# A change to a kernel

A Trainium2 kernel in raw Bass. Each change is traced through the code before it is run; then its result is given, and at the end why.

## The inputs

From the reference program:

~~~python
kernel_name = 'mk_macaron_d1_jaxref_r4_499d14'
~~~

The reference program's inputs, by name, type and shape:

~~~text
L0_attn_x: float32 [16, 512, 256]
L0_attn_norm_w: float32 [256]
L0_attn_norm_b: float32 [256]
L0_attn_Win: float32 [256, 1024]
L0_attn_conv_w: float32 [512, 1, 4]
L0_attn_conv_b: float32 [512]
L0_attn_dt_w: float32 [512, 512]
L0_attn_dt_b: float32 [512]
L0_attn_A_log: float32 [512, 64]
L0_attn_D: float32 [512]
L0_attn_Bp: float32 [512, 64]
L0_attn_Cp: float32 [512, 64]
L0_attn_Wout: float32 [512, 256]
L0_ffn_kernel: float32 [256, 256]
L0_ffn_bias: float32 [256]
L0_ffn_a: float32 [256, 16]
L0_ffn_b: float32 [16, 256]
~~~

## The kernel

This version passes the check below. Parts that the changes do not touch are left out, as marked.

~~~python
from contextlib import ExitStack
import concourse.bass as bass
from concourse import mybir
P = 128
NB, T, DM = 16, 512, 256
DI, DS, DC = 512, 64, 4
RANK = 16
EPS = 1e-5
QMAX = 7.0
ROUND = 12582912.0
KM, KI, NJ = DM // P, DI // P, T // P
HP = P // 2
GS = 4
NBLK = DS // GS
GN = NBLK * KI
HALF = GN // 2
START = 48
DAR, HR = 2, 4
PAIR = NJ // 2
fp32 = mybir.dt.float32
# ... lines 21 to 42 stand in the diff
    with nc.Block() as block:
        @block.sync
        def _(sp):
            for s in counters:
                sp.sem_inc(s, START)
def tools(nc, ctx, counters=None):
    def sb(name, shape, dt=fp32):
        return ctx.enter_context(nc.sbuf_tensor(name, shape, dt))
    def pb(name, shape, dt=fp32):
        return ctx.enter_context(nc.psum_tensor(name, shape, dt))
    def sem(name):
        s = ctx.enter_context(nc.semaphore(name))
        if counters is not None:
            counters.append(s)
        return s
# ... lines 58 to 88 left out
                    sp.dma_start(c["Wout"][side:side + HP, tile, :], w["Wout"][ch:ch + HP, :]).then_inc(k_big, 16)
# ... lines 90 to 106 left out
            nc.tensor.matmul(pm[0:1, 0:P], mx[:, :], c["ident"][:, :], start=True, stop=True).then_inc(k_row, 1)
# ... lines 108 to 134 left out
            link(nc.vector.scalar_tensor_tensor(out=c["Wf"][:, :, :], in0=pab[:, :, :], scalar=0.5, in1=wq[:, :, :],
                                                op0=ALU.mult, op1=ALU.add))
            dve.wait_ge(k_small, 11 * 16)
            link(nc.vector.tensor_scalar(c["bias"][:, :], biasr[:, :], 0.5, None, ALU.mult))
            link(nc.vector.tensor_copy(c["ones"][:, :], one[:, :]))
# ... lines 140 to 146 left out
                nc.vector.tensor_scalar(c["diagD"][:, k, :], c["ident"][:, :], c["D"][:, k:k + 1], None, ALU.mult).then_inc(k_d, 1)
def mean_of(nc, act, tag, root, x, junk, mean, seq):
    act.wait_ge(root, at(seq))
    for j in range(NJ):
        last = nc.scalar.activation(junk[:, j, :], x[:, j, :], ACT.Copy, scale=-1.0 / DM, accum_out=mean[:, j:j + 1])
    last.then_inc(tag, 1)
def squares_of(nc, act, tag, x, junk, mean, var, seq):
    act.wait_ge(tag, at(2 * seq + 1))
    for j in range(NJ):
        last = nc.scalar.activation(junk[:, j, :], x[:, j, :], ACT.Square, bias=mean[:, j:j + 1], accum_out=var[:, j:j + 1])
# ... lines 157 to 166 left out
def normalize(nc, act, flip, x, out, rs, bias, done, seq):
    act.wait_ge(flip, at(2 * seq + 2))
    for j in range(NJ):
        last = nc.scalar.activation(out[:, j, :], x[:, j, :], ACT.Identity, scale=rs[:, j:j + 1], bias=bias[:, j:j + 1])
    last.then_inc(done, 1)
def layers(nc, sb, pb, sem, counters, c, dram):
    X, X1, XA = sb("X", [P, NJ, DM]), sb("X1", [P, NJ, DM]), sb("XA", [P, NJ, DM])
    X2 = sb("X2", [P, NJ, DM])
    XN, XNT = sb("XN", [P, NJ, DM]), sb("XNT", [P, KM, T])
    junk = sb("junk", [P, NJ, DM], mybir.dt.bfloat16)
    norms = sb("norms", [P, 4, 5, NJ])
# ... lines 178 to 194 stand in the diff
    (ln1, root1, flip1, n1), (ln2, root2, flip2, n2), (ln3, root3, flip3, n3), (lnc, rootc, flipc, nc_done) = (
        [sem(f"{what}{i}") for what in ("ln", "root", "flip", "n")] for i in ("1", "2", "3", "c"))
# ... lines 197 to 210 stand in the diff
    def tokens_of(d, b):
        return dram[d][bass.ds(b, 1)].rearrange("o (j p) d -> p (o j) d", p=P)
    def ffns(b):
        return min(b + 2, NB) if isinstance(b, int) else b + 2
# ... lines 215 to 223 left out
    begin(nc, counters)
    with nc.Block() as block:
        @block.sync
# ... lines 227 to 236 stand in the diff
                sp.dma_start(ZL[:, k % 2, :], tile_of("z", b, k)).then_inc(z_in[k % 2], 16)
            def load_du(b, k):
# ... lines 239 to 262 stand in the diff
                        load_du(b, n - 2)
# ... lines 264 to 292 stand in the diff
        def _(act):
            def take_xs(q, m):
                act.wait_ge(mm_x, at(KI * q + m + 1))
                act.wait_ge(conv, at(KI * q + m - 1))
                nc.scalar.activation(xs[:, m % 2, DC - 1:], pP[:, :], ACT.Copy).then_inc(xs_out, 1)
# ... lines 298 to 304 stand in the diff
            def silu_z(q, m):
                act.wait_ge(mm_z, at(KI * q + m + 1))
                act.wait_ge(z_st[m % 2], at(16 * (2 * q + m // 2)))
                nc.scalar.activation(zo[:, m % 2, :], pP[:, :], ACT.Silu).then_inc(z_done, 1)
            def softplus(q, m):
# ... lines 310 to 313 left out
                act.wait_ge(exp_done, at(n))
                nc.scalar.activation(absv[:, :], v, ACT.Abs, bias=c["dt_b"][:, m:m + 1]).then_inc(abs_done, 1)
                nc.scalar.activation(relu[:, :], v, ACT.Relu, bias=c["dt_b"][:, m:m + 1]).then_inc(relu_done, 1)
# ... lines 317 to 343 stand in the diff
                    if proj and n in when["xs"]:
                        take_xs(q, when["xs"].index(n))
                    if proj and n in when["u"]:
# ... lines 347 to 355 left out
                    if close and n == when["norm c"][1]:
                        squares_of(nc, act, lnc, X2, junk, normc[0], normc[1], c_)
                    if close and n == when["norm c"][2]:
# ... lines 359 to 364 stand in the diff
                        act.wait_ge(tc, at(2 * c_ + i + 1))
                        nc.scalar.activation(XNT[:, :, i * PAIR * P:(i + 1) * PAIR * P], pA[:, :, :], ACT.Copy).then_inc(tc_out, 1)
                    if proj and n in when["z"]:
# ... lines 368 to 372 left out
                    if ffn and n == when["norm 1"][0]:
                        act.wait_ge(x_in, at(16 * a + 16))
                        act.wait_ge(n1, at(a))
                        mean_of(nc, act, ln1, root1, X, junk, norm1[0], a)
                    if ffn and n == when["norm 1"][1]:
                        squares_of(nc, act, ln1, X, junk, norm1[0], norm1[1], a)
# ... lines 379 to 395 stand in the diff
                        nc.scalar.activation(XNT[:, :, i * PAIR * P:(i + 1) * PAIR * P], pA[:, :, :], ACT.Copy).then_inc(t1_out, 1)
                    if ffn and n in when["x1"]:
# ... lines 398 to 417 left out
                        squares_of(nc, act, ln3, XA, junk, norm3[0], norm3[1], a)
                    if ffn and n == when["norm 3"][2]:
# ... lines 420 to 425 stand in the diff
                        act.wait_ge(t2, at(2 * a + i + 1))
                        for k_ in range(KM):
                            last = nc.scalar.activation(hT[:, k_, i * PAIR * P:(i + 1) * PAIR * P], pA[:, k_, :], ACT.Identity,
                                                        scale=c["norm_w"][:, k_:k_ + 1], bias=c["norm_b"][:, k_:k_ + 1])
# ... lines 430 to 433 left out
        def _(dve):
            def gate(b, k):
                dve.wait_ge(summed, at(GN * b + HALF * (k // 2) + HALF))
                dve.wait_ge(z_in[k % 2], at(16 * (2 * b + k // 2 + 1)))
                dve.wait_ge(y_mm, at(2 * b))
# ... lines 439 to 476 stand in the diff
                    if ffn and n in when["norm 2"]:
                        invert(nc, dve, root2, flip2, norm2[2], norm2[3], a)
# ... lines 479 to 496 stand in the diff
                    if close and n in turns["norm c"]:
                        shift_of(nc, pool, flipc, normc[0], normc[3], normc[4], c_)
                    if ffn and n in turns["norm 1"]:
                        shift_of(nc, pool, flip1, norm1[0], norm1[3], norm1[4], a)
                    if ffn and n in turns["norm 2"]:
                        shift_of(nc, pool, flip2, norm2[0], norm2[3], norm2[4], a)
                    if ffn and n in turns["norm 3"]:
                        shift_of(nc, pool, flip3, norm3[0], norm3[3], norm3[4], a)
                    if proj and n in when["dt"]:
                        m = when["dt"].index(n)
                        s = KI * q + m
                        pool.wait_ge(soft1, at(s + 1))
                        pool.wait_ge(ln_done, at(s + 1))
                        nc.gpsimd.tensor_tensor(lnv[:, :], lnv[:, :], ev1[:, :], ALU.subtract).then_inc(soft2, 1)
                        pool.wait_ge(soft2, at(s + 1))
                        pool.wait_ge(relu_done, at(s + 1))
# ... lines 513 to 519 stand in the diff
                        nc.gpsimd.tensor_tensor(X1[:, :, :], X1[:, :, :], XA[:, :, :], ALU.add).then_inc(r_done, 1)
            steps(pool, step)
        @block.tensor
        def _(pe):
            def project(q, m, col, done):
                for k in range(KM):
# ... lines 526 to 541 stand in the diff
                        last = nc.tensor.transpose(pA[:, k, j * P:(j + 1) * P], XN[:, i * PAIR + j, k * P:(k + 1) * P], c["ident"][:, :])
# ... lines 543 to 658 stand in the diff
        c = {n: sb("w_" + n, s) for n, s in (
            ("ident", [P, P]), ("taps", [P, KI, DC, P]), ("diagD", [P, KI, P]), ("negA", [P, KI, DS]), ("Wf", [P, KM, DM]), ("bias", [1, DM]), ("ones", [1, P]),
# ... lines 661 to 664 left out
        with ExitStack() as own:
            counters = []
            sb, pb, sem = tools(nc, own, counters)
# ... lines 668 to 683 left out
~~~

## The check

Each version is built for the chip and then run in the instruction-level simulator with its race detector on. The run must end, and the outputs must be finite and agree with the reference within bounds. A version can fail by a data race, a semaphore race, a deadlock, NaN or inf, wrong values, a read of memory that it has not written, or a refusal by the build. The simulator fills memory that was never written with NaN and refuses most reads of bytes that still belong to an earlier tile.

## Change 1, to the kernel above

~~~diff
--- before.py
+++ after.py
@@ -21,22 +21,20 @@
 ALU = mybir.AluOpType
 ACT = mybir.ActivationFunctionType
 AX = mybir.AxisListType
-SPS = {"load r": (2,), "load x": (3,), "store B, C": (28,), "store dt": (32, 39, 44, 50), "store z": (33, 40, 45, 51),
-       "load z": (28, 29, 36, 37), "store out": (33,), "store r": (54,)}
-ACTS = {"xs": (4, 6, 16, 18), "u": (8, 12, 20, 22), "B, C": (25,), "dt": (27, 34, 39, 45), "z": (31, 37, 42, 48),
-        "norm c": (15, 16, 18, 22), "norm 1": (5, 7, 9, 29), "norm 2": (44, 46, 47, 51), "norm 3": (52, 53, 54, 58),
-        "turn c": (24, 26), "turn 1": (35, 37), "turn 3": (60, 63), "x2": (10, 14), "out": (30, 32), "x1": (40, 43),
-        "log": (28, 35, 40, 46)}
-DVES = {"norm c": (19,), "norm 1": (14,), "norm 2": (48,), "norm 3": (55,), "soft": (29, 36, 41, 47)}
-POOLS = {"dt": (30, 37, 42, 48), "r": (52,)}
-PES = {"xs": (0, 2, 12, 14), "conv": (4, 8, 16, 18), "B, C": (21,), "dt": (23, 30, 35, 41), "z": (27, 33, 38, 44),
-       "y": (6, 10), "turn c": (20, 22), "ffn c": (26, 28), "turn 1": (31, 33), "ffn 1": (36, 39), "turn 3": (56, 59)}
-SPS0 = SPS | {"store z": (60, 61, 62, 63), "load x": (0,), "store r": (24,)}
-ACTS0 = ACTS | {"z": (46, 47, 48, 49), "norm 1": (5, 5, 5, 6), "turn 1": (9, 11), "norm 2": (15, 15, 15, 17),
-                "norm 3": (19, 19, 19, 21), "turn 3": (50, 51), "x1": (13, 14), "log": (27, 34, 39, 45)}
-DVES0 = DVES | {"norm 1": (5,), "norm 2": (19,), "norm 3": (22,)}
-POOLS0 = POOLS | {"r": (20,)}
-PES0 = PES | {"z": (42, 43, 44, 45), "turn 1": (5, 7), "ffn 1": (9, 11), "turn 3": (46, 47)}
+SPS = {"load x": (0,), "load r": (2,), "store B": (25,), "store C": (28,), "store dt": (33, 38, 45, 52), "store z": (33, 40, 47, 54),
+       "store u": (37, 44, 51, 57), "load z": (28, 29, 36, 37), "store out": (49,), "store r": (50,)}
+ACTS = {"xs": (2, 4, 12, 14), "u": (7, 10, 17, 20), "B": (23,), "C": (26,), "dt": (29, 34, 41, 48), "log": (30, 35, 42, 49),
+        "z": (31, 38, 45, 52), "turn u": (36, 43, 50, 56), "keep u": (57, 59), "x2": (11, 15),
+        "norm 1": (2, 3, 4, 8), "norm c": (16, 19, 21, 24), "norm 2": (33, 39, 40, 44), "norm 3": (47, 51, 52, 55),
+        "turn 1": (18, 21), "x1": (27, 32), "turn c": (35, 37), "out": (42, 46), "turn 3": (58, 60)}
+DVES = {"norm 1": (4,), "norm c": (21,), "norm 2": (40,), "norm 3": (52,), "soft": (30, 35, 42, 49)}
+POOLS = {"dt": (30, 35, 42, 49), "r": (44,)}
+PES = {"xs": (0, 2, 10, 12), "conv": (4, 7, 14, 17), "B": (20,), "C": (23,), "dt": (26, 31, 38, 45), "z": (29, 36, 43, 50),
+       "turn u": (34, 41, 48, 53), "y": (6, 11), "turn 1": (16, 19), "ffn 1": (22, 28), "turn c": (33, 35), "ffn c": (37, 42),
+       "turn 3": (56, 58)}
+PARTS = {"conv": 2, "B": 2, "C": 2, "dt": 2}
+LATER = {"y": ((6, 9), (11, 13)), "ffn 1": ((22, 25), (28, 30)), "ffn c": ((37, 40), (42, 44))}
+EL = P * T
 def at(n):
     return START + n
 def begin(nc, counters):
@@ -178,17 +176,17 @@
     norm1, norm2, norm3, normc = ([norms[:, i, what, :] for what in range(5)] for i in range(4))
     hT, U = sb("hT", [P, KM, T]), sb("U", [P, KI, T])
     xs = sb("xs", [P, 2, DC - 1 + T])
-    zo, BC = sb("zo", [P, 2, T]), sb("BC", [P, T])
-    absv, ev, lnv, ev1, relu = (sb(n, [P, T]) for n in ("absv", "ev", "lnv", "ev1", "relu"))
-    dto, duo = sb("dto", [P, T]), sb("duo", [P, T])
-    DT, DU, ZL = sb("DT", [P, KI, T]), sb("DU", [P, 2, T]), sb("ZL", [P, 2, T])
+    zo, Co = sb("zo", [P, 2, T]), sb("Co", [DS, T])
+    absv, lnv, ev1, relu = (sb(n, [P, T]) for n in ("absv", "lnv", "ev1", "relu"))
+    dto, duo, uto = sb("dto", [P, T]), sb("duo", [P, T]), sb("uto", [P, T])
+    DT, UT, ZL = sb("DT", [P, KI, T]), sb("UT", [P, KI, T]), sb("ZL", [P, 2, T])
     U2 = sb("U2", [P, 2, T])
-    Bb, Cb = sb("Bb", [P, 2, GS, T]), sb("Cb", [P, 2, GS, T])
+    Bd, Cb = sb("Bd", [P, 2, 2, T]), sb("Cb", [P, 2, GS, T])
+    BT, blank = sb("BT", [P, NJ, DS]), sb("blank", [P, T])
     dA, H = sb("dA", [P, DAR, GS, T]), sb("H", [P, HR, GS, T])
     YG = sb("YG", [P, KI, T])
     Y = [pb(f"Y{k}", [P, T]) for k in range(2)]
-    pDU = pb("pDU", [P, 2, T])
-    pUB = pb("pUB", [P, 2, T])
+    pUB = pb("pUB", [P, 2, 2 * T])
     pP = pb("pP", [P, T])
     pA = pb("pA", [P, 2, DM])
     x_in, x1_done, r_done, r_st, h_out = sem("x_in"), sem("x1_done"), sem("r_done"), sem("r_st"), sem("h_out")
@@ -197,14 +195,14 @@
     t1, t1_out, ffn1, t2 = sem("t1"), sem("t1_out"), sem("ffn1"), sem("t2")
     r_in, y_mm, x2_done = sem("r_in"), sem("y_mm"), sem("x2_done")
     tc, tc_out, ffnc, o_done, o_st = sem("tc"), sem("tc_out"), sem("ffnc"), sem("o_done"), sem("o_st")
-    zero, mm_x, mm_z, mm_bc, mm_dt = sem("zero"), sem("mm_x"), sem("mm_z"), sem("mm_bc"), sem("mm_dt")
-    xs_out, conv, u_done, z_done, bc_out = sem("xs_out"), sem("conv"), sem("u_done"), sem("z_done"), sem("bc_out")
+    zero, mm_x, mm_z, mm_b, mm_c, mm_dt, mm_ut = (sem(n) for n in ("zero", "mm_x", "mm_z", "mm_b", "mm_c", "mm_dt", "mm_ut"))
+    xs_out, conv, u_done, z_done, b_out, c_out, ut_out = (sem(n) for n in ("xs_out", "conv", "u_done", "z_done", "b_out", "c_out", "ut_out"))
     abs_done, relu_done, exp_done, ln_done, one_done = sem("abs_done"), sem("relu_done"), sem("exp_done"), sem("ln_done"), sem("one_done")
     soft1, soft2, dt_done, du_done = sem("soft1"), sem("soft2"), sem("dt_done"), sem("du_done")
-    z_st, bc_st, dt_st, du_st = [sem(f"z_st{i}") for i in range(2)], sem("bc_st"), sem("dt_st"), sem("du_st")
+    z_st, c_st, dt_st, ut_st = [sem(f"z_st{i}") for i in range(2)], sem("c_st"), sem("dt_st"), sem("ut_st")
     z_in, du_in = [sem(f"z_in{i}") for i in range(2)], [sem(f"du_in{k}") for k in range(KI)]
-    bc_in = [sem(f"bc_in{i}") for i in range(2)]
-    du_up, u_kept, pe_go = sem("du_up"), sem("u_kept"), sem("pe_go")
+    d_in, c_in = [sem(f"d_in{i}") for i in range(2)], [sem(f"c_in{i}") for i in range(2)]
+    u_kept, pe_go, d_blank, d_st = sem("u_kept"), sem("pe_go"), sem("d_blank"), sem("d_st")
     decay, forced, state_done, times_c, summed, skip, gated = (sem(n) for n in ("decay", "forced", "state_done", "times_c", "summed", "skip", "gated"))
     def tile_of(d, b, k):
         return dram[d][bass.ds(b, 1), k * P + 1:(k + 1) * P + 1, :].rearrange("o p t -> p (o t)")
@@ -227,10 +225,21 @@
         def _(sp):
             def load_block(b, seq, units):
                 blk = seq % NBLK
-                for dst, lo, used in ((Bb, 0, forced), (Cb, DS, times_c)):
-                    sp.wait_ge(used, at(2 * units))
-                    src = dram["bc"][bass.ds(b, 1), lo + GS * blk + 1:lo + GS * (blk + 1) + 1, :].rearrange("o s t -> o (s t)")
-                    sp.dma_start(dst[:, seq % 2].rearrange("p s t -> p (s t)"), src.to_broadcast([P, GS * T])).then_inc(bc_in[seq % 2], 16)
+                sp.wait_ge(forced, at(2 * units))
+                diag = dram["diag"][bass.ds(b, 1), (2 * blk + 1) * EL:(2 * blk + 3) * EL].rearrange("o (i p f) -> p (o i) f", p=P, f=T)
+                sp.dma_start(Bd[:, seq % 2], diag).then_inc(d_in[seq % 2], 16)
+                sp.wait_ge(times_c, at(2 * units))
+                rows = dram["c"][bass.ds(b, 1), GS * blk + 1:GS * (blk + 1) + 1, :].rearrange("o s t -> o (s t)")
+                sp.dma_start(Cb[:, seq % 2].rearrange("p s t -> p (s t)"), rows.to_broadcast([P, GS * T])).then_inc(c_in[seq % 2], 16)
+            def store_diagonals(q):
+                sp.wait_ge(b_out, at(q + 1))
+                with nc.allow_non_contiguous_dma(reason="pairs of numbers on diagonals"):
+                    for j in range(NJ):
+                        for r in range(2):
+                            lo = EL + r * HP * T + j * P
+                            spot = dram["diag"][bass.ds(q, 1), lo:lo + DS // 2 * EL].rearrange("o (i x) -> (o i) x", x=EL)
+                            spot = spot[:, 0:HP * (T + 2)].rearrange("i (p x) -> p i x", x=T + 2)[:, :, 0:2]
+                            sp.dma_start(spot, BT[r * HP:r * HP + HP, j, :].rearrange("p (i s) -> p i s", s=2)).then_inc(d_st, 16)
             def load_z(b, k):
                 sp.wait_ge(gated, at(KI * b + k - 1))
                 sp.wait_ge(z_st[k % 2], at(16 * (2 * b + k // 2 + 1)))
@@ -239,24 +248,29 @@
                 sp.wait_ge(decay, at(GN * (b - 1) + HALF * (k // 2) + HALF - 1 + k % 2))
                 sp.wait_ge(dt_st, at(16 * (KI * b + k + 1)))
                 sp.dma_start(DT[:, k, :], tile_of("dt", b, k)).then_inc(du_in[k], 16)
-                sp.wait_ge(du_up, at(KI * b + k - 1))
-                sp.wait_ge(du_st, at(16 * (KI * b + k + 1)))
-                sp.dma_start(DU[:, k % 2, :], tile_of("du", b, k)).then_inc(du_in[k], 16)
+                sp.wait_ge(ut_st, at(16 * (KI * b + k + 1)))
+                sp.dma_start(UT[:, k, :], tile_of("ut", b, k)).then_inc(du_in[k], 16)
             def store_z(q, m):
                 sp.wait_ge(z_done, at(KI * q + m + 1))
                 sp.dma_start(tile_of("z", q, m), zo[:, m % 2, :]).then_inc(z_st[m % 2], 16)
-            def store_du(q, m):
+            def store_dt(q, m):
                 sp.wait_ge(dt_done, at(KI * q + m + 1))
                 sp.dma_start(tile_of("dt", q, m), dto[:, :]).then_inc(dt_st, 16)
-                sp.wait_ge(du_done, at(KI * q + m + 1))
-                sp.dma_start(tile_of("du", q, m), duo[:, :]).then_inc(du_st, 16)
+            def store_u(q, m):
+                sp.wait_ge(ut_out, at(KI * q + m + 1))
+                sp.dma_start(tile_of("ut", q, m), uto[:, :]).then_inc(ut_st, 16)
             def step(b, scan, close, proj, ffn):
                 c_, q, a = b - 1, b + 1, b + 2
-                when = SPS if scan or close else SPS0
+                when = SPS
                 for n in range(GN):
                     seq = n // 2
                     if close and n == 0:
                         sp.wait_ge(o_st, at(16 * c_))
+                    if proj and n == 0:
+                        sp.wait_ge(d_blank, at(16 * (DS // 2) * (q + 1)))
+                    if ffn and n in when["load x"]:
+                        sp.wait_ge(x1_done, at(2 * a))
+                        sp.dma_start(X[:, :, :], tokens_of("x", a)).then_inc(x_in, 16)
                     if scan and n % 2 == 0 and seq < 2 * NBLK - 1:
                         load_block(b, seq + 1, GN * b + n)
                     if scan and n in (4, 5):
@@ -264,29 +278,35 @@
                     if close and n in when["load r"]:
                         sp.wait_ge(r_st, at(16 * c_ + 16))
                         sp.dma_start(X2[:, :, :], tokens_of("r", c_)).then_inc(r_in, 16)
+                    if ffn and n % 2 == 0:
+                        sp.dma_start(dram["diag"][bass.ds(a, 1), (seq + 1) * EL:(seq + 2) * EL].rearrange("o (p f) -> p (o f)", p=P),
+                                     blank[:, :]).then_inc(d_blank, 16)
                     if proj and n in when["store z"]:
                         store_z(q, when["store z"].index(n))
-                    if ffn and n in when["load x"]:
-                        sp.wait_ge(x1_done, at(2 * a))
-                        sp.dma_start(X[:, :, :], tokens_of("x", a)).then_inc(x_in, 16)
                     if scan and n in when["load z"]:
                         load_z(b, when["load z"].index(n))
                     if close and n in when["store out"]:
                         sp.wait_ge(o_done, at(2 * c_ + 2))
                         sp.dma_start(tokens_of("out", c_), X2[:, :, :]).then_inc(o_st, 16)
-                    if proj and n in when["store B, C"]:
-                        sp.wait_ge(bc_out, at(q + 1))
-                        sp.dma_start(dram["bc"][bass.ds(q, 1), 1:2 * DS + 1, :].rearrange("o p t -> p (o t)"), BC[:, :]).then_inc(bc_st, 16)
+                    if proj and n in when["store B"]:
+                        store_diagonals(q)
+                    if proj and n in when["store C"]:
+                        sp.wait_ge(c_out, at(q + 1))
+                        sp.dma_start(dram["c"][bass.ds(q, 1), 1:DS + 1, :].rearrange("o p t -> p (o t)"), Co[:, :]).then_inc(c_st, 16)
                     if proj and n in when["store dt"]:
-                        store_du(q, when["store dt"].index(n))
+                        store_dt(q, when["store dt"].index(n))
+                    if proj and n in when["store u"]:
+                        store_u(q, when["store u"].index(n))
                     if ffn and n in when["store r"]:
                         sp.wait_ge(r_done, at(a + 1))
                         sp.dma_start(tokens_of("r", a), X1[:, :, :]).then_inc(r_st, 16)
                     if proj and n in (GN - 4, GN - 3):
                         load_du(q, n - GN + 4)
                     if proj and n == GN - 2:
-                        sp.wait_ge(bc_st, at(16 * q + 16))
+                        sp.wait_ge(d_st, at(16 * 2 * NJ * (q + 1)))
+                        sp.wait_ge(c_st, at(16 * q + 16))
                         load_block(q, 0, GN * q - 2)
+            sp.wait_ge(zero, at(2))
             steps(sp, step)
             sp.wait_ge(o_st, at(16 * NB))
         @block.scalar
@@ -298,7 +318,7 @@
             def silu_u(q, m):
                 act.wait_ge(conv, at(KI * q + m + 1))
                 act.wait_ge(mm_dt, at(KI * q))
-                act.wait_ge(du_done, at(KI * q))
+                act.wait_ge(mm_ut, at(KI * q))
                 act.wait_ge(skip, at(KI * q - 2))
                 act.wait_ge(u_kept, at(2 * q))
                 nc.scalar.activation(U[:, m, :], pP[:, :], ACT.Silu, bias=c["conv_b"][:, m:m + 1]).then_inc(u_done, 1)
@@ -317,27 +337,29 @@
             def logarithm(q, m):
                 n = KI * q + m
                 act.wait_ge(abs_done, at(n + 1))
-                nc.scalar.activation(ev[:, :], absv[:, :], ACT.Exp, scale=-1.0).then_inc(exp_done, 1)
+                nc.scalar.activation(absv[:, :], absv[:, :], ACT.Exp, scale=-1.0).then_inc(exp_done, 1)
                 act.wait_ge(exp_done, at(n + 1))
-                nc.scalar.activation(lnv[:, :], ev[:, :], ACT.Ln, bias=1.0).then_inc(ln_done, 1)
-                nc.scalar.activation(ev1[:, :], ev[:, :], ACT.Copy, bias=1.0).then_inc(one_done, 1)
+                nc.scalar.activation(lnv[:, :], absv[:, :], ACT.Ln, bias=1.0).then_inc(ln_done, 1)
+                nc.scalar.activation(ev1[:, :], absv[:, :], ACT.Copy, bias=1.0).then_inc(one_done, 1)
+            def turned(q, m):
+                act.wait_ge(mm_ut, at(KI * q + m + 1))
+                act.wait_ge(ut_st, at(16 * (KI * q + m)))
+                nc.scalar.activation(uto[:, :], pP[:, :], ACT.Copy).then_inc(ut_out, 1)
             def step(b, scan, close, proj, ffn):
                 c_, q, a = b - 1, b + 1, b + 2
-                when = ACTS if scan or close else ACTS0
+                when = ACTS
                 for n in range(GN):
                     blk, k = n % HALF // 2, 2 * (n // HALF) + n % 2
                     if scan:
                         if blk == 0:
                             act.wait_ge(du_in[k], at(32 * b + 32))
-                            act.wait_ge(forced, at(2 * (GN * b + n - 1)))
-                            nc.scalar.activation(pDU[:, n % 2, :], DU[:, n % 2, :], ACT.Copy).then_inc(du_up, 1)
                         act.wait_ge(state_done, at(2 * (GN * b + n + 1 - DAR)))
                         for j in range(GS):
-                            last = nc.scalar.activation(dA[:, n % DAR, j, 1:], DT[:, k, 1:], ACT.Exp,
+                            last = nc.scalar.activation(dA[:, n % DAR, j, :], DT[:, k, :], ACT.Exp,
                                                         scale=c["negA"][:, k, GS * blk + j:GS * blk + j + 1])
                         last.then_inc(decay, 1)
-                    if proj and n in (36, 38):
-                        m = 2 + (n - 36) // 2
+                    if proj and n in when["keep u"]:
+                        m = 2 + when["keep u"].index(n)
                         act.wait_ge(u_done, at(KI * q + m + 1))
                         act.wait_ge(skip, at(KI * q))
                         nc.scalar.activation(U2[:, m % 2, :], U[:, m, :], ACT.Copy).then_inc(u_kept, 1)
@@ -359,6 +381,7 @@
                         root_of(nc, act, lnc, rootc, normc[1], normc[2], c_)
                     if close and n == when["norm c"][3]:
                         act.wait_ge(t2, at(2 * ffns(b)))
+                        act.wait_ge(t1, at(2 * ffns(b + 1)))
                         normalize(nc, act, flipc, X2, XN, normc[3], normc[4], nc_done, c_)
                     if close and n in when["turn c"]:
                         i = when["turn c"].index(n)
@@ -379,17 +402,22 @@
                     if ffn and n == when["norm 1"][2]:
                         root_of(nc, act, ln1, root1, norm1[1], norm1[2], a)
                     if ffn and n == when["norm 1"][3]:
-                        act.wait_ge(tc, at(2 * a - 4))
                         act.wait_ge(t2, at(2 * a))
                         normalize(nc, act, flip1, X, XN, norm1[3], norm1[4], n1, a)
-                    if proj and n in when["B, C"]:
-                        act.wait_ge(mm_bc, at(q + 1))
-                        act.wait_ge(bc_st, at(16 * q))
-                        nc.scalar.activation(BC[:, :], pP[:, :], ACT.Copy).then_inc(bc_out, 1)
+                    if proj and n in when["B"]:
+                        act.wait_ge(mm_b, at(q + 1))
+                        act.wait_ge(d_st, at(16 * 2 * NJ * q))
+                        nc.scalar.activation(BT[:, :, :].rearrange("p j s -> p (j s)"), pP[:, 0:NJ * DS], ACT.Copy).then_inc(b_out, 1)
+                    if proj and n in when["C"]:
+                        act.wait_ge(mm_c, at(q + 1))
+                        act.wait_ge(c_st, at(16 * q))
+                        nc.scalar.activation(Co[:, :], pP[0:DS, :], ACT.Copy).then_inc(c_out, 1)
                     if proj and n in when["dt"]:
                         softplus(q, when["dt"].index(n))
                     if proj and n in when["log"]:
                         logarithm(q, when["log"].index(n))
+                    if proj and n in when["turn u"]:
+                        turned(q, when["turn u"].index(n))
                     if ffn and n in when["turn 1"]:
                         i = when["turn 1"].index(n)
                         act.wait_ge(t1, at(2 * a + i + 1))
@@ -420,6 +448,7 @@
                         root_of(nc, act, ln3, root3, norm3[1], norm3[2], a)
                     if ffn and n == when["norm 3"][3]:
                         act.wait_ge(t1, at(2 * a + 2))
+                        act.wait_ge(tc, at(2 * a - 4))
                         normalize(nc, act, flip3, XA, XN, norm3[3], norm3[4], n3, a)
                     if ffn and n in when["turn 3"]:
                         i = when["turn 3"].index(n)
@@ -439,38 +468,32 @@
                 nc.vector.tensor_tensor(YG[:, k, :], Y[k % 2][:, :], ZL[:, k % 2, :], ALU.mult).then_inc(gated, 1)
             def step(b, scan, close, proj, ffn):
                 c_, q, a = b - 1, b + 1, b + 2
-                when = DVES if scan or close else DVES0
+                when = DVES
                 for n in range(GN):
-                    blk, k = n % HALF // 2, 2 * (n // HALF) + n % 2
-                    if close and n in (1, 2):
-                        gate(c_, n + 1)
-                    if scan and n in (HALF + 1, HALF + 2):
-                        gate(b, n - HALF - 1)
+                    if close and n == 2:
+                        gate(c_, 2)
+                        gate(c_, 3)
+                    if scan and n == HALF + 2:
+                        gate(b, 0)
+                        gate(b, 1)
                     if scan:
-                        h, u = H[:, n % HR], GN * b + n
-                        if blk == 0:
-                            dve.wait_ge(du_up, at(KI * b + k + 1))
-                        if n % 2 == 0:
-                            dve.wait_ge(bc_in[blk % 2], at(32 * (b * NBLK + n // 4 + 1)))
+                        u = GN * b + n
                         for i in range(2):
-                            j = 2 * i
-                            dve.wait_ge(state_done, at(2 * u + i))
-                            nc.vector.tensor_tensor(pUB[:, :, :], Bb[:, blk % 2, j:j + 2, :], pDU[:, n % 2, :].unsqueeze(1).to_broadcast([P, 2, T]),
-                                                    ALU.mult).then_inc(forced, 1)
                             if i == 0:
                                 dve.wait_ge(decay, at(u + 1))
                                 dve.wait_ge(summed, at(u + 1 - HR))
                             dve.wait_ge(forced, at(2 * u + i + 1))
-                            nc.vector.tensor_tensor_scan(h[:, j:j + 2, :].rearrange("p s t -> p (s t)"),
-                                                         dA[:, n % DAR, j:j + 2, :].rearrange("p s t -> p (s t)"),
-                                                         pUB[:, :, :].rearrange("p s t -> p (s t)"), 0.0,
-                                                         ALU.mult, ALU.add).then_inc(state_done, 1)
+                            for j in range(2):
+                                last = nc.vector.tensor_tensor_scan(H[:, n % HR, 2 * i + j, :], dA[:, n % DAR, 2 * i + j, :],
+                                                                    pUB[:, i, :].rearrange("p (t s) -> p s t", s=2)[:, j, :], 0.0,
+                                                                    ALU.mult, ALU.add)
+                            last.then_inc(state_done, 1)
                     if close and n in when["norm c"]:
                         invert(nc, dve, rootc, flipc, normc[2], normc[3], c_)
                     if proj and n in when["soft"]:
                         m = KI * q + when["soft"].index(n)
                         dve.wait_ge(one_done, at(m + 1))
-                        nc.vector.scalar_tensor_tensor(out=ev1[:, :], in0=ev1[:, :], scalar=-1.0, in1=ev[:, :],
+                        nc.vector.scalar_tensor_tensor(out=ev1[:, :], in0=ev1[:, :], scalar=-1.0, in1=absv[:, :],
                                                        op0=ALU.add, op1=ALU.subtract).then_inc(soft1, 1)
                     if ffn and n in when["norm 1"]:
                         invert(nc, dve, root1, flip1, norm1[2], norm1[3], a)
@@ -479,18 +502,19 @@
                     if ffn and n in when["norm 3"]:
                         invert(nc, dve, root3, flip3, norm3[2], norm3[3], a)
             nc.vector.memset(xs[:, :, 0:DC - 1], 0.0).then_inc(zero, 1)
-            nc.vector.memset(dA[:, :, :, 0:1], 0.0).then_inc(zero, 1)
+            nc.vector.memset(blank[:, :], 0.0).then_inc(zero, 1)
             dve.wait_ge(zero, at(2))
             steps(dve, step)
         @block.gpsimd
         def _(pool):
             def step(b, scan, close, proj, ffn):
                 c_, q, a = b - 1, b + 1, b + 2
-                when = POOLS if scan or close else POOLS0
-                turns = DVES if scan or close else DVES0
+                when, turns = POOLS, DVES
                 for n in range(GN):
                     blk, h = n % HALF // 2, H[:, n % HR]
                     if scan:
+                        if n % 2 == 0:
+                            pool.wait_ge(c_in[blk % 2], at(16 * (b * NBLK + n // 4 + 1)))
                         for j in range(0, GS, 2):
                             pool.wait_ge(state_done, at(2 * (GN * b + n) + j // 2 + 1))
                             nc.gpsimd.tensor_tensor(h[:, j:j + 2, :], h[:, j:j + 2, :], Cb[:, blk % 2, j:j + 2, :], ALU.mult).then_inc(times_c, 1)
@@ -513,7 +537,7 @@
                         pool.wait_ge(dt_st, at(16 * s))
                         nc.gpsimd.tensor_tensor(dto[:, :], lnv[:, :], relu[:, :], ALU.add).then_inc(dt_done, 1)
                         pool.wait_ge(dt_done, at(s + 1))
-                        pool.wait_ge(du_st, at(16 * s))
+                        pool.wait_ge(mm_ut, at(s))
                         nc.gpsimd.tensor_tensor(duo[:, :], dto[:, :], U[:, m, :], ALU.mult).then_inc(du_done, 1)
                     if ffn and n in when["r"]:
                         pool.wait_ge(n2, at(a + 1))
@@ -526,16 +550,67 @@
                     last = nc.tensor.matmul(pP[:, :], c["Win"][:, k, col + m * P:col + (m + 1) * P], hT[:, k, :],
                                             start=(k == 0), stop=(k == KM - 1))
                 last.then_inc(done, 1)
-            def convolve(q, m):
-                pe.wait_ge(xs_out, at(KI * q + m + 1))
-                for j in range(DC):
+            def convolve(q, m, part):
+                for j in (2 * part, 2 * part + 1):
                     last = nc.tensor.matmul(pP[:, :], c["taps"][:, m, j, :], xs[:, m % 2, j:j + T], start=(j == 0), stop=(j == DC - 1))
-                last.then_inc(conv, 1)
-            def project_u(weight, m, done):
-                for k in range(KI):
-                    last = nc.tensor.matmul(pP[:, :], weight[:, k, m * P:(m + 1) * P], U[:, k, :],
-                                            start=(k == 0), stop=(k == KI - 1))
-                last.then_inc(done, 1)
+                if part:
+                    last.then_inc(conv, 1)
+            def project_u(out, weight, lo, width, part, done):
+                for k in (2 * part, 2 * part + 1):
+                    last = nc.tensor.matmul(out, weight[:, k, lo:lo + width], U[:, k, :], start=(k == 0), stop=(k == KI - 1))
+                if part:
+                    last.then_inc(done, 1)
+            def columns(x, j):
+                return x.rearrange("p (t j) -> p j t", j=NJ)[:, j]
+            def turn_b(part):
+                for j in (2 * part, 2 * part + 1):
+                    for k in range(KI):
+                        last = nc.tensor.matmul(pP[:, j * DS:(j + 1) * DS], columns(U[:, k, :], j), c["bc_w"][:, k, 0:DS],
+                                                start=(k == 0), stop=(k == KI - 1))
+                if part:
+                    last.then_inc(mm_b, 1)
+            def turn_u():
+                for j in range(NJ):
+                    last = nc.tensor.matmul(pP[:, j * P:(j + 1) * P], columns(duo[:, :], j), c["ident"][:, :], is_transpose=True,
+                                            start=True, stop=True)
+                last.then_inc(mm_ut, 1)
+            def force(b, n, i):
+                blk, k, u = n % HALF // 2, 2 * (n // HALF) + n % 2, GN * b + n
+                if i == 0 and blk == 0:
+                    pe.wait_ge(du_in[k], at(32 * b + 32))
+                if i == 0 and n % 2 == 0:
+                    pe.wait_ge(d_in[blk % 2], at(16 * (b * NBLK + n // 4 + 1)))
+                pe.wait_ge(state_done, at(2 * u + i - 1))
+                for j in range(NJ):
+                    for r in range(2):
+                        rows = slice(r * HP, r * HP + HP)
+                        out = pUB[:, i, r * T:(r + 1) * T].rearrange("p (t j s) -> p j t s", j=NJ, s=2)[:, j]
+                        last = nc.tensor.matmul(out, UT[rows, k, j * P:(j + 1) * P],
+                                                Bd[rows, blk % 2, i, j * P:(j + 1) * P].rearrange("p (t s) -> p t s", s=2),
+                                                start=True, stop=True)
+                last.then_inc(forced, 1)
+            def skip_over(b, n):
+                k = 2 * (n // HALF) + n % 2
+                pe.wait_ge(u_done, at(KI * b + k + 1))
+                pe.wait_ge(u_kept, at(2 * b + max(k - 1, 0)))
+                pe.wait_ge(gated, at(KI * b + k // 2 * 2))
+                pe.sem_inc(pe_go, 1)
+                for r in range(2):
+                    rows, side = slice(r * HP, r * HP + HP), slice(k % 2 * HP, k % 2 * HP + HP)
+                    last = nc.tensor.matmul(Y[r][side, :], c["diagD"][rows, k, rows], U[rows, k, :] if k < 2 else U2[rows, k - 2, :],
+                                            start=True, stop=False)
+                last.then_inc(skip, 1)
+            def add_states(b, n, half):
+                pe.wait_ge(times_c, at(2 * (GN * b + n + 1) + half + 1))
+                pe.sem_inc(pe_go, 1)
+                for j in (2 * half, 2 * half + 1):
+                    for r in range(2):
+                        rows = slice(r * HP, r * HP + HP)
+                        for i in range(2):
+                            last = nc.tensor.matmul(Y[r][i * HP:i * HP + HP, :], c["ident"][rows, rows], H[rows, (n + i) % HR, j, :],
+                                                    start=False, stop=(n % HALF == HALF - 2 and j == GS - 1))
+                if half:
+                    last.then_inc(summed, 2)
             def transpose(i, done):
                 for j in range(PAIR):
                     for k in range(KM):
@@ -543,116 +618,120 @@
                 last.then_inc(done, 1)
             def keep(j, x, i):
                 return nc.tensor.matmul(pA[:, j, :], c["ident"][:, :], x[:, i * PAIR + j, :], start=False, stop=True)
-            def feed_forward(i, x, done):
-                for j in range(PAIR):
-                    lo = (i * PAIR + j) * P
-                    nc.tensor.matmul(pA[:, j, :], c["ones"][:, :], c["bias"][:, :], start=True, stop=False)
-                    for k in range(KM):
-                        nc.tensor.matmul(pA[:, j, :], XNT[:, k, lo:lo + P], c["Wf"][:, k, :], start=False, stop=False)
-                    last = keep(j, x, i)
-                last.then_inc(done, 1)
-            def step(b, scan, close, proj, ffn):
+            def feed_forward(i, x, j, done):
+                lo = (i * PAIR + j) * P
+                nc.tensor.matmul(pA[:, j, :], c["ones"][:, :], c["bias"][:, :], start=True, stop=False)
+                for k in range(KM):
+                    nc.tensor.matmul(pA[:, j, :], XNT[:, k, lo:lo + P], c["Wf"][:, k, :], start=False, stop=False)
+                last = keep(j, x, i)
+                if j:
+                    last.then_inc(done, 1)
+            def give_back(i, j):
+                for k in range(KI):
+                    nc.tensor.matmul(pA[:, j, :], YG[:, k, (i * PAIR + j) * P:(i * PAIR + j + 1) * P], c["Wout"][:, k, :],
+                                     start=(k == 0), stop=False)
+                last = keep(j, X2, i)
+                if j:
+                    last.then_inc(y_mm, 1)
+            def other(b, n, close, proj, ffn):
                 c_, q, a = b - 1, b + 1, b + 2
-                when = PES if scan or close else PES0
-                for n in range(GN):
-                    blk, k = n % HALF // 2, 2 * (n // HALF) + n % 2
-                    if scan and blk == 0:
-                        pe.wait_ge(u_done, at(KI * b + k + 1))
-                        pe.wait_ge(u_kept, at(2 * b + max(k - 1, 0)))
-                        pe.wait_ge(gated, at(KI * b + k // 2 * 2))
-                        pe.sem_inc(pe_go, 1)
-                        for r in range(2):
-                            rows, side = slice(r * HP, r * HP + HP), slice(k % 2 * HP, k % 2 * HP + HP)
-                            last = nc.tensor.matmul(Y[r][side, :], c["diagD"][rows, k, rows], U[rows, k, :] if k < 2 else U2[rows, k - 2, :],
-                                                    start=True, stop=False)
-                        last.then_inc(skip, 1)
-                    if scan and n % 2 == 1:
-                        for j in range(GS):
-                            if j % 2 == 0:
-                                pe.wait_ge(times_c, at(2 * (GN * b + n) + j // 2 + 1))
-                                pe.sem_inc(pe_go, 1)
-                            for r in range(2):
-                                rows = slice(r * HP, r * HP + HP)
-                                for i in range(2):
-                                    last = nc.tensor.matmul(Y[r][i * HP:i * HP + HP, :], c["ident"][rows, rows], H[rows, (n - 1 + i) % HR, j, :],
-                                                            start=False, stop=(blk == NBLK - 1 and j == GS - 1))
-                        last.then_inc(summed, 2)
-                    if proj and n in when["xs"]:
-                        m = when["xs"].index(n)
+                for m in range(KI):
+                    if proj and n == PES["xs"][m]:
                         if m == 0:
                             pe.wait_ge(h_out, at(2 * q + 2))
-                            pe.wait_ge(z_done, at(KI * q))
+                            pe.wait_ge(ut_out, at(KI * q))
                         pe.wait_ge(xs_out, at(KI * q + m))
-                        pe.wait_ge(u_done, at(KI * q + (m if m == 2 else 0)))
+                        pe.wait_ge(u_done, at(KI * q + (2 if m >= 2 else 0)))
                         project(q, m, 0, mm_x)
-                    if proj and n in when["conv"]:
-                        m = when["conv"].index(n)
-                        pe.wait_ge(xs_out, at(KI * q + (m // 2) * 2 + 2))
-                        pe.wait_ge(u_done, at(KI * q + m))
-                        convolve(q, m)
-                    if proj and n in when["B, C"]:
+                    for part in range(2):
+                        if proj and n == PES["conv"][m] + part:
+                            pe.wait_ge(xs_out, at(KI * q + m // 2 * 2 + 2))
+                            pe.wait_ge(u_done, at(KI * q + m))
+                            convolve(q, m, part)
+                        if proj and n == PES["dt"][m] + part:
+                            pe.wait_ge(c_out, at(q + 1))
+                            pe.wait_ge(z_done, at(KI * q + m))
+                            project_u(pP[:, :], c["dt_w"], m * P, P, part, mm_dt)
+                    if proj and n == PES["z"][m]:
+                        pe.wait_ge(relu_done, at(KI * q + m + 1))
+                        pe.wait_ge(ut_out, at(KI * q + m))
+                        project(q, m, DI, mm_z)
+                    if proj and n == PES["turn u"][m]:
+                        pe.wait_ge(relu_done, at(KI * q + min(m + 2, KI)))
+                        pe.wait_ge(z_done, at(KI * q + (KI if m == KI - 1 else m + 1)))
+                        pe.wait_ge(du_done, at(KI * q + m + 1))
+                        turn_u()
+                for part in range(2):
+                    if proj and n == PES["B"][0] + part:
                         pe.wait_ge(u_done, at(KI * q + KI))
-                        project_u(c["bc_w"], 0, mm_bc)
-                    if proj and n in when["dt"]:
-                        m = when["dt"].index(n)
-                        pe.wait_ge(bc_out, at(q + 1))
-                        pe.wait_ge(relu_done, at(KI * q + m))
-                        if scan:
-                            pe.wait_ge(z_done, at(KI * q + m))
-                        project_u(c["dt_w"], m, mm_dt)
-                    if proj and n in when["z"]:
-                        m = when["z"].index(n)
-                        pe.wait_ge(relu_done, at(KI * q + (m + 1 if scan else KI)))
-                        pe.wait_ge(z_done, at(KI * q + m))
-                        project(q, m, DI, mm_z)
-                    if close and n in when["y"]:
-                        i = when["y"].index(n)
-                        pe.wait_ge(gated, at(KI * c_ + KI))
-                        pe.wait_ge(r_in, at(16 * c_ + 16))
-                        pe.wait_ge(h_out, at(2 * ffns(b)))
-                        pe.wait_ge(x2_done, at(2 * c_ + i))
-                        for j in range(PAIR):
-                            for k_ in range(KI):
-                                nc.tensor.matmul(pA[:, j, :], YG[:, k_, (i * PAIR + j) * P:(i * PAIR + j + 1) * P],
-                                                 c["Wout"][:, k_, :], start=(k_ == 0), stop=False)
-                            last = keep(j, X2, i)
-                        last.then_inc(y_mm, 1)
-                    if close and n in when["turn c"]:
-                        i = when["turn c"].index(n)
+                        turn_b(part)
+                    if proj and n == PES["C"][0] + part:
+                        pe.wait_ge(b_out, at(q + 1))
+                        project_u(pP[0:DS, :], c["bc_w"], DS, DS, part, mm_c)
+                for i in range(PAIR):
+                    for j in range(PAIR):
+                        if close and n == LATER["y"][i][j]:
+                            pe.wait_ge(gated, at(KI * c_ + KI))
+                            pe.wait_ge(r_in, at(16 * c_ + 16))
+                            pe.wait_ge(h_out, at(2 * ffns(b)))
+                            pe.wait_ge(x2_done, at(2 * c_ + i))
+                            give_back(i, j)
+                        if ffn and n == LATER["ffn 1"][i][j]:
+                            pe.wait_ge(t1_out, at(2 * a + 2))
+                            pe.wait_ge(x_in, at(16 * a + 16))
+                            pe.wait_ge(x1_done, at(2 * a + i))
+                            feed_forward(i, X, j, ffn1)
+                        if close and n == LATER["ffn c"][i][j]:
+                            pe.wait_ge(tc_out, at(2 * c_ + 2))
+                            pe.wait_ge(x2_done, at(2 * c_ + 2))
+                            pe.wait_ge(o_done, at(2 * c_ + i))
+                            feed_forward(i, X2, j, ffnc)
+                    if ffn and n == PES["turn 1"][i]:
+                        pe.wait_ge(n1, at(a + 1))
+                        pe.wait_ge(h_out, at(2 * a))
+                        pe.wait_ge(x2_done, at(2 * a - 4))
+                        pe.wait_ge(t1_out, at(2 * a + i))
+                        transpose(i, t1)
+                    if close and n == PES["turn c"][i]:
                         pe.wait_ge(nc_done, at(c_ + 1))
                         pe.wait_ge(x2_done, at(2 * c_ + 2))
+                        pe.wait_ge(x1_done, at(2 * ffns(b + 1)))
                         pe.wait_ge(tc_out, at(2 * c_ + i))
                         transpose(i, tc)
-                    if close and n in when["ffn c"]:
-                        i = when["ffn c"].index(n)
-                        pe.wait_ge(tc_out, at(2 * c_ + 2))
-                        pe.wait_ge(x2_done, at(2 * c_ + 2))
-                        pe.wait_ge(o_done, at(2 * c_ + i))
-                        feed_forward(i, X2, ffnc)
-                    if ffn and n in when["turn 1"]:
-                        i = when["turn 1"].index(n)
-                        pe.wait_ge(n1, at(a + 1))
-                        pe.wait_ge(h_out, at(2 * a))
-                        pe.wait_ge(o_done, at(2 * a - 4))
-                        pe.wait_ge(t1_out, at(2 * a + i))
-                        transpose(i, t1)
-                    if ffn and n in when["ffn 1"]:
-                        i = when["ffn 1"].index(n)
-                        pe.wait_ge(t1_out, at(2 * a + 2))
-                        pe.wait_ge(x_in, at(16 * a + 16))
-                        pe.wait_ge(x1_done, at(2 * a + i))
-                        feed_forward(i, X, ffn1)
-                    if ffn and n in when["turn 3"]:
-                        i = when["turn 3"].index(n)
+                    if ffn and n == PES["turn 3"][i]:
                         pe.wait_ge(n3, at(a + 1))
                         pe.wait_ge(x1_done, at(2 * a + 2))
+                        pe.wait_ge(o_done, at(2 * a - 4))
                         pe.wait_ge(h_out, at(2 * a + i))
                         transpose(i, t2)
+            def step(b, scan, close, proj, ffn):
+                for n in range(GN):
+                    if scan and n + 1 < GN:
+                        force(b, n + 1, 0)
+                    if proj and n + 1 == GN:
+                        force(b + 1, 0, 0)
+                    if n % 2:
+                        other(b, n, close, proj, ffn)
+                    if scan and n % 2 == 0 and n:
+                        add_states(b, n - 2, 1)
+                    if close and n == 0:
+                        add_states(b - 1, GN - 2, 1)
+                    if scan and n + 1 < GN:
+                        force(b, n + 1, 1)
+                    if proj and n + 1 == GN:
+                        force(b + 1, 0, 1)
+                    if n % 2 == 0:
+                        other(b, n, close, proj, ffn)
+                    if scan and n % HALF == 1:
+                        skip_over(b, n - 1)
+                        skip_over(b, n)
+                    if scan and n % 2:
+                        add_states(b, n - 1, 0)
             steps(pe, step)
 def macaron(nc, w, out):
     dram = {"x": w["x"], "out": out}
-    for name, shape in (("r", [NB, T, DM]), ("z", [NB, DI + 1, T]), ("dt", [NB, DI + 1, T]), ("du", [NB, DI + 1, T]),
-                        ("bc", [NB, 2 * DS + 1, T])):
+    for name, shape in (("r", [NB, T, DM]), ("z", [NB, DI + 1, T]), ("dt", [NB, DI + 1, T]), ("ut", [NB, DI + 1, T]),
+                        ("c", [NB, DS + 1, T]), ("diag", [NB, (DS // 2 + 2) * EL])):
         dram[name] = nc.dram_tensor("scratch_" + name, shape, fp32).ap()
     with ExitStack() as ctx:
         sb, _, _ = tools(nc, ctx)
~~~

### Trace

1. Hunks in order.
 - Tables: one schedule per engine replaces the `...0` variants; adds `PARTS`, `LATER`, `EL = P*T = 65536`.
 - Buffers: `BC`, `ev`, `DU`, `Bb`, `pDU` go; `Co`, `uto`, `UT`, `Bd`, `BT`, `blank` come; `pUB` becomes [P, 2, 2T].
 - Semaphores: `mm_b`, `mm_c`, `mm_ut`, `b_out`, `c_out`, `ut_out`, `c_st`, `ut_st`, `d_in`, `c_in`, `d_blank`, `d_st` come; `du_up`, `du_st`, `bc_*` go.
 - SP: loads `Bd` diagonals and `Cb`; scatters `BT` into `diag`; blanks `diag`.
 - ACT: in-place exp in `absv`, `turned`, split B/C copies, whole-width `dA`.
 - DVE: gates in pairs, scans per state reading `pUB`.
 - Pool: waits `c_in`; `duo` guarded by `mm_ut`.
 - PE: `force`, `turn_b`, `turn_u`, split projections, `add_states` delayed.
 - DRAM: `ut`, `c`, `diag`.

2. PSUM space. `Y` takes 2 banks, `pUB` 2*1024*4 = 8 KiB = 4 banks, `pP` 1, `pA` 2*256*4 = 2 KiB = 1. The total is 8, all of PSUM. The setup uses PSUM (`pm`, `pab`) under its own scope; the old layout was 2+2+2+1+1 = 8 as well, so nothing grows.

3. SBUF. Removed per partition: `BC` 2 KiB, `ev` 2, `DU` 4, `Bb` 2*4*512*4 = 16 KiB; total 24. Added: `Co` 2, `uto` 2, `UT` 8, `Bd` 2*2*512*4 = 8 KiB, `BT` 4*64*4 = 1, `blank` 2; total 23. The footprint shrinks by 1 KiB.

4. `diag` geometry. The shape is (32+2)*65536 per sequence. The load for blk reads (2blk+1)*EL to (2blk+3)*EL as i, p, f; blk 15 ends at 33*EL, inside 34*EL. The store starts at lo = EL + r*64*512 + j*128 and spans 32*EL; the maximum end is 33*EL + 32768 + 384, inside 34*EL. The slice 0:64*514 = 32896 < 65536. Element (i,p,s) sits at EL*(i+1) + (r*64+p)*512 + j*128 + 2p + s, so row r*64+p, column j*128+2p+s, with p<64: columns stay in block j. That is a diagonal of pairs, matching `Bd[rows, .., j*P:(j+1)*P]` as (t s). The source is `BT[r*64+p, j, 2i+s]`, same p, i, s order.

5. Token order. `columns(x, j)` takes tokens t*4+j, so `BT[t, j, s]` is B of token 4t+j. `force` computes, for stationary `UT[rows, k, j*P..]` (64 x 128: channel along columns) and moving diagonal (64 x 64 x 2): out[ch, t, s] = UT[r*64+t, j, ch]*B[4(r*64+t)+j, 2i'+s]. Output `pUB[:, i, r*T:(r+1)*T]` as (t j s) with t=64, j=4, s=2, total 512: column r*512 + t*8+j*2+s, which is token (r*64+t)*4+j times 2 plus s. DVE reads `(t s) -> s t`, token order. Which two states: `Bd` i index selects pair 2blk+i, states 4blk+2i+{0,1}; DVE uses `dA[.., 2i+j]`. They agree.

6. `uto`: `turn_u` transposes columns [128 ch x 128 tokens] into `pP[:, j*P..]`, partition = token index t, column = ch. It gives `UT[t, k, j*128+ch]`. Good. The fp32 transpose writes fp32 into PSUM.

7. `has_written` in `force`: each matmul has start=True and stop=True in one bank with 8-step columns; four j and one r per bank. A start clears bits over the bank, not data, and nothing accumulates, so packed outputs survive, as the Trainium skill's PSUM page says for packed transposes. Row tiles are the issue: r=0 uses rows 0-63 and r=1 rows 64-127. r=0 writes bank 2i and r=1 bank 2i+1, so different row tiles hit different banks. Within one bank only one row group writes.

8. Is the bank of i safe against DVE? `force(b,n,i)` waits `state_done >= 2u+i-1`. The earlier use of pair i at unit u-1 is scan number 2(u-1)+i, finishing at 2u-2+i+1 = 2u+i-1. Exact. `forced` counts 2u+i+1 by the time scan i waits. Two banks of i are disjoint from the other i, so no bank conflict.

9. `add_states` and `skip_over`: row tiles. `Y[r]` takes rows r only, for both i sides (column tiles), so each bank has one row group. `gate` combines: `Y[k%2]*ZL[k%2]` would need the full contraction; rows 64r of diagD give output channels 64r. `Y[r][i*64..]` is k parity i, channels 64r+; so bank r holds channels of half r for k=0 and 1. `gate` reads `Y[k%2]` with YG row mixed; `Wout` is loaded at `[side:side+HP]` accordingly. Unchanged layout.

10. Y's accumulation order. At n=1: `skip_over(0)`, `skip_over(1)`, then `add_states(b,0,0)`. Skip for k=0 starts bank r side 0; k=1 starts side 1; different quadrants. At n=2, `add_states(b,0,1)`. At n=HALF=32, `add_states(b,30,1)` with stop; at n=33 the skip waits `gated >= KI*b+2`. DVE gates at n=34 with `summed >= GN*b+HALF`: add at n=32 gives 32. DVE reaches n=34 needs `forced` for units 32, 33: `force(b,33)` is issued at n=32, before the blocking skip at n=33. DVE at n=34 gates before its scan, so no cycle there. DVE units 32 and 33 need `summed >= u+1-HR`: u=33 needs 30. Good. ACT decay for n=34, in advance, needs state_done only.
 H reuse: u=n needs summed n-3; n=3 needs 0 and n=4 needs 1, hence 2, from `add_states(0,1)` at PE step n=2, which follows `force(b,3,0)`; no cycle.

11. `times_c` in `add_states`: waits 2(GN*b+n+1)+half+1 covers units n and n+1 pairs. At PE n=1 half 0 needs Pool on unit 1, pair 0; `force(b,1)` was issued at n=0. At n=2: `force(b,3,0)` waits `state_done >= 2*3-1=5`, unit 2 pair 0; DVE has force 2 issued at n=1. Good.

12. End of loop: `close` at n=0 issues `add_states(b-1,62,1)`. `force(b+1,0,0)` at n=63 waits `du_in`, `d_in` for block 0 of q. SP at n=60,61 loads k 0..1; k 2,3 at n 4,5. `du_in[k] >= 32q+32`: DT and UT. `load_du` for k=0 waits `decay`, `dt_st`, `ut_st 16*(KI q+k+1)`, stored at "store u" 37. `UT[:, k]` overwrite: who orders it against `force` of the prior step reading `UT[k]`? It waits `decay >= GN(b-1)+32*(k//2)+31+k%2`; for k=0, decay unit 30 done. decay unit 30 (count 31) follows `state_done >= 2(30+1-2)=58`, unit 28 done. But `UT[0]` is last read by `force` of unit 30, needing state_done 59..60. Is it ordered? load k=0 at SP n=60: SP earlier executed `load_block(b, seq+1, GN*b+n)`, waiting `forced >= 2(GN*b+n)` with n=60 at the same step, before `load_du`. So forced 120 covers unit 59; unit 30 is long done. k=2 at the next step's n=4: `load_block` waits units GN*b+4 completed, covering prior unit 62. k=3 likewise unit 63. k=1 at n=61: unit 31 done.

13. `Bd` reuse: `load_block` for seq+1 waits `forced 2*(GN*b+n)`, n=2seq; slot (seq+1)%2 was used by seq-1, units 2seq-2, 2seq-1: covered. `load_block(q,0,GN*q-2)` writes slot 0, last used by seq 30, units 60,61; seq 31 has 62: covered. `Cb` same by `times_c`.

14. `d_in` on PE: force(b,n,0) even n waits 16*(b*NBLK+n//4+1), slot `blk%2`. For n=2 (blk 1) slot 1: 16*(16b+1). n=32 (blk 0, second half): slot 0, loads seq 0,2,..; seq=16 is number 8 -> 16b+9 with n//4=8. Right; 16 loads per slot per sequence.
 SP deadlock check: SP at n issues seq+1 load needing forced for n-1; PE at n+1 forces n+2 later. SP blocking on "store" waits must not need later units. SP "store B" at n=25 waits `b_out`, ACT at 23, PE at 20-21; fine. "store u" 57 waits ut_out, ACT 56, PE 53. "store z" 54: ACT 52, PE 50. "store dt" 52: dt_done Pool 49, ACT 48/49, PE 45.

15. The pP chain. dt m=0 at PE 26,27 waits c_out (C at PE 23,24, ACT 26). ACT dt at 29; z at PE 29 waits relu; ACT 31; dt1 at PE 31 waits z_done 1; turn u0 at 34 waits relu m+2=2 (ACT 34), z_done 1, du_done 1. z1 at PE 36 waits relu 2, ut_out 1 (ACT 36). dt2 at 38 waits z_done 2; turn u1 at 41 waits relu 3 (ACT 41). z2 at 43, ut_out 2. dt3 at 45; turn u2 at 48 waits relu 4 (ACT 48); z3 at 50 waits ut_out 3 (ACT 50); turn u3 at 53 waits z_done 4. Consistent. xs0 next waits ut_out 4.
 ACT at 36 needs PE's 34; PE at 34 waits ACT 34 items, whose dA needs units before 33. No cycle. ACT at 34 runs softplus after decay 34, needing state_done unit 32. Pool `duo` waits mm_ut(s), fine.

16. pP overlap: conv0 at PE 4,5; xs 0 and 2. m=0: silu at ACT 7; conv1 at 7 waits u_done 1, ACT 7 u. PE 7 needs ACT 7; ACT 7 needs decay 7, state_done unit 5, force(5) at PE 4. Good. xs2 at 10 waits u_done 2 (ACT 10); xs3 at 12 waits xs_out 3 (ACT 12); conv 14. Same-index order on ACT: scan exp first, then these.

17. pA chain: y at 6,9 (x2 ACT 11) / 11,13 (15); turn 1 at 16 waits x2_done 2a-4 = 2c_+2; ACT 18; 19; ACT 21; ffn 1 at 22,25; x1 27; 28,30; x1 32; turn c 33 waits x1_done; ACT 35; ffn c 37,40,out 42; 42,44,out 46; turn 3 56 waits o_done. Order holds. XN: norm 1 writes at ACT 8, needing t2(2a), the previous step's 58. norm c at 24 waits t1(2*ffns(b+1)): ffns(b+1)=b+3=a+1, so 2a+2, turn 1 done at PE 19. norm 3 at 55 waits tc(2a-4)=2c_+2... with c_=a-3, 2c_+2 = 2a-4. Good. XNT written by turn c at 35 after ffn 1 reads (x1_done via tc). Turn 3 goes into hT. XNT by turn 1 follows o_done? Turn 1 now waits x2_done only, but turn 3 at the prior step waited o_done for that c_, so PE order covers it.

18. hT overwrite at ACT 58 and 60: z reads hT up to PE 50, mm_z waited by ACT at 52. U: silu_u of the next q writes U[0] at ACT 7 with mm_ut(KI q), u_kept and skip. `skip` wait KI*q-2: U[0], U[1] read by skip at n=1. For q=b+1: 4b+2, done at PE n=1. PE steps 0 to 4 do not block on it. U[2], U[3] kept at 57,59. Pool reads U for duo, ordered through du_done, mm_ut.
 U2 write waits skip KI*q = all skips of b, done at n=33. Fine.

19. Scatter into `diag` follows blanking: SP waits `d_blank 16*32*(q+1)`; blanks issue at even n for a, 32 of them, plus one per seq; q's blanks were at the earlier step, and the next step's n=0 wait precedes any of a's new increments. Tile (seq+1) covers EL..33EL; the r and j offsets stay inside. `zero 2` orders `blank`. At the prologue, b=-2 does ffn only, b=-1 proj, no scan: `proj` and n+1==GN forces unit 0 at the end with `state_done >= -1`, below START. Fine.

20. `dA` whole width: each state's scan is now separate with initial 0.0, so column 0 needs no zero; the memset goes with it. `DT` column 0 is loaded. In-place exp: logarithm writes `absv` after waiting abs_done, and softplus's exp_done wait n now guards only the Exp; the next `Abs` overwrites `absv`, which Ln and `ev1` Copy read on ACT, and DVE's `soft` reads as in1. Abs for m+1 waits exp_done n only on visible lines; DVE soft at m: who orders its read before Abs of m+1? ACT dt1 at 34 vs soft 30: decay at n=34 waits state_done unit 32 both, which DVE issues after soft at 30, so completion follows in queue; m=1: soft 35, ACT dt 41, state_done unit 39. m=2: 42 versus 48. When no scan (b=-1) that cover disappears; yet PE dt1 waits z_done 1 and mm_z... turn u0 (needing du_done 1, so soft2, soft1) is after dt1 at PE 31. Does softplus(1)'s Abs follow soft1(0)? Lines 310-313 are left out; in the printed part only exp_done is awaited. Formerly `ev` was guarded by logarithm of m+1, whose ACT wait was also only abs_done; `ev` vs soft then relied on something as well. `ev1` Copy at m+1 would need soft2, and none is printed there either.

21. At b=-1 the path is: ACT at 31 silu z0 needs mm_z1, PE 29 after relu 1; dt1 PE 31 after z_done 1; ACT 34 softplus(1). DVE soft(0) needs one_done 1 only. Nothing on that printed path waits for soft1, so with the scan off, Abs(1) may be unordered against soft(0), unless the omitted head of `softplus` waits, where `v` and n are formed. The hidden lines hold four lines including `n =`, `v =` and waits; a wait on soft1 or du_done there would close it, and the old `lnv`/`ev1`/`relu` reuse in that prologue needs one: `relu` is read by Pool before Relu(1), and old PE had no du_done wait, so a guard must stand there.

22. Forecast: no certain fault found. The riskiest new access is Abs reusing `absv` while DVE reads it; the `relu` reuse implies a guard in the omitted lines. Other doubts are strided DMA descriptors of 8 bytes, and the strided PSUM matmul outputs, each within a bank. A pass is the more likely result.

Verdict before the run: it passes the check (chance of passing: 66 in 100).

### Result

The version passed the check. It also gave the right result on a Trainium2 chip.

## Why change 1 passed

A near version deadlocked:

~~~text
DeadlockException: Deadlock detected!
simulate(): machine quiescent with 16 timeline(s) still parked — deadlock:
  core 0 I-11106: parked on SemWait { wait: SyncWait { sync_type: semaphore, id: 189, ant_name: Some("times_c"), wait_mode: sem_ge_imm, wait_value: Some(135), wait_reg: None }, receive_overhead_ns: 12 }
  core 0 I-2521: parked on SemWait { wait: SyncWait { sync_type: semaphore, id: 188, ant_name: Some("state_done"), wait_mode: sem_ge_imm, wait_value: Some(140), wait_reg: None }, receive_overhead_ns: 8 }
[cut]
~~~

From that version to this one (the hunks that bear on the fault; 4 others are left out):

~~~diff
--- before.py
+++ after.py
@@ -178,6 +178,6 @@
     xs = sb("xs", [P, 2, DC - 1 + T])
     zo, Co = sb("zo", [P, 2, T]), sb("Co", [DS, T])
-    absv, ev, lnv, ev1, relu = (sb(n, [P, T]) for n in ("absv", "ev", "lnv", "ev1", "relu"))
-    dto, duo = sb("dto", [P, T]), sb("duo", [P, T])
+    absv, lnv, ev1, relu = (sb(n, [P, T]) for n in ("absv", "lnv", "ev1", "relu"))
+    dto, duo, uto = sb("dto", [P, T]), sb("duo", [P, T]), sb("uto", [P, T])
     DT, UT, ZL = sb("DT", [P, KI, T]), sb("UT", [P, KI, T]), sb("ZL", [P, 2, T])
     U2 = sb("U2", [P, 2, T])
@@ -259,5 +259,5 @@
             def store_u(q, m):
                 sp.wait_ge(ut_out, at(KI * q + m + 1))
-                sp.dma_start(tile_of("ut", q, m), duo[:, :]).then_inc(ut_st, 16)
+                sp.dma_start(tile_of("ut", q, m), uto[:, :]).then_inc(ut_st, 16)
             def step(b, scan, close, proj, ffn):
                 c_, q, a = b - 1, b + 1, b + 2
@@ -338,11 +338,12 @@
                 n = KI * q + m
                 act.wait_ge(abs_done, at(n + 1))
-                nc.scalar.activation(ev[:, :], absv[:, :], ACT.Exp, scale=-1.0).then_inc(exp_done, 1)
+                nc.scalar.activation(absv[:, :], absv[:, :], ACT.Exp, scale=-1.0).then_inc(exp_done, 1)
                 act.wait_ge(exp_done, at(n + 1))
-                nc.scalar.activation(lnv[:, :], ev[:, :], ACT.Ln, bias=1.0).then_inc(ln_done, 1)
-                nc.scalar.activation(ev1[:, :], ev[:, :], ACT.Copy, bias=1.0).then_inc(one_done, 1)
+                nc.scalar.activation(lnv[:, :], absv[:, :], ACT.Ln, bias=1.0).then_inc(ln_done, 1)
+                nc.scalar.activation(ev1[:, :], absv[:, :], ACT.Copy, bias=1.0).then_inc(one_done, 1)
             def turned(q, m):
                 act.wait_ge(mm_ut, at(KI * q + m + 1))
-                nc.scalar.activation(duo[:, :], pP[:, :], ACT.Copy).then_inc(ut_out, 1)
+                act.wait_ge(ut_st, at(16 * (KI * q + m)))
+                nc.scalar.activation(uto[:, :], pP[:, :], ACT.Copy).then_inc(ut_out, 1)
             def step(b, scan, close, proj, ffn):
                 c_, q, a = b - 1, b + 1, b + 2
@@ -493,5 +494,5 @@
                         m = KI * q + when["soft"].index(n)
                         dve.wait_ge(one_done, at(m + 1))
-                        nc.vector.scalar_tensor_tensor(out=ev1[:, :], in0=ev1[:, :], scalar=-1.0, in1=ev[:, :],
+                        nc.vector.scalar_tensor_tensor(out=ev1[:, :], in0=ev1[:, :], scalar=-1.0, in1=absv[:, :],
                                                        op0=ALU.add, op1=ALU.subtract).then_inc(soft1, 1)
                     if ffn and n in when["norm 1"]:
@@ -537,5 +538,5 @@
                         nc.gpsimd.tensor_tensor(dto[:, :], lnv[:, :], relu[:, :], ALU.add).then_inc(dt_done, 1)
                         pool.wait_ge(dt_done, at(s + 1))
-                        pool.wait_ge(ut_st, at(16 * s))
+                        pool.wait_ge(mm_ut, at(s))
                         nc.gpsimd.tensor_tensor(duo[:, :], dto[:, :], U[:, m, :], ALU.mult).then_inc(du_done, 1)
                     if ffn and n in when["r"]:
~~~

The change could most easily have broken where Pool reuses `duo`. The line that holds is `pool.wait_ge(mm_ut, at(s))`. For m = 2 Pool reaches it at n = 42, and PE turns m = 1 at n = 41, needing Pool only through unit 39, since its last `times_c` wait before that is 2 * 39 + 2 = 80 in `add_states` at n = 40. `turned` copies to `uto`, so the store no longer holds `duo`.

The near version waited there on `ut_st` for `at(16 * s)`, because `turned` wrote back into `duo`. Pool at n = 42 then needs the store of m = 1, which SP issues at n = 44. Earlier in that SP trip, `load_block` waits `times_c` for 2 * 44 = 88, which is Pool through unit 43. That is a cycle. The m = 1 trip escaped: Pool at 35 multiplies unit 35 first, SP at 36 needs 72, and the store comes at 37.

The message fits b = 0. 135 - 48 = 87 matches PE in `add_states` at n = 43, waiting for unit 43's first pair. 140 - 48 = 92 is likely ACT at n = 47, since unit 45 cannot be forced. SP's 136 and Pool's wait likely stand in the cut part. The rule, from the code: each engine's stream stops at an unmet wait. Folding `ev` into `absv` frees the 2 KiB that `uto` takes.

The trace in hindsight. Step 15 touched the deciding line but closed it with "Pool `duo` waits mm_ut(s), fine", without placing PE 41 before Pool 42. Step 14 checked SP's store waits but did not count the `times_c` wait in `load_block` against Pool. The outcome was right; this risk was closed only by assertion.

No recounted number is false, but step 19's "plus one per seq" is loose: the 32 blanks of a step are one per `seq`, and no more are issued, which is what the wait of 16 * 32 per sequence needs.

Steps 20 to 22 rested on left-out lines of `softplus`: "a guard must stand there" is a guess, and step 22 ranked that reuse of `absv` as the riskiest. The pass, with the race detector on, settles that doubt for the simulator, and also the doubts about 8-byte descriptors and strided PSUM outputs.

To carry over. When a staging buffer gains a second writer or its reuse wait changes, place the awaited instruction in its engine's step order and check the waits that engine meets before it, here SP's `times_c` wait ahead of the store, against the waiting engine's own progress.
